# A change to a kernel

A Trainium2 kernel in Tile for eight cores. Each change is traced through the code before it is run; then its result is given, and at the end why.

## The inputs

From the reference program:

~~~python
kernel_name = 'mk_macaron_d1_jaxref_r8_591c04'
~~~

The reference program's inputs, by name, type and shape, before any split over the cores:

~~~text
L0_attn_x: bfloat16 [4, 512, 128]
L0_attn_Wa: bfloat16 [128, 16]
L0_attn_ba: bfloat16 [16]
L0_attn_We: bfloat16 [128, 16]
L0_attn_be: bfloat16 [16]
L0_attn_Wi: bfloat16 [128, 128]
L0_attn_Wo: bfloat16 [128, 128]
L0_attn_Wv: bfloat16 [128, 128]
L0_attn_Wout: bfloat16 [128, 128]
L0_attn_chi: bfloat16 [16]
L0_attn_beta_p: bfloat16 [16]
L0_attn_iv_p: bfloat16 [16]
L0_attn_ov_p: bfloat16 [16]
L0_ffn_gate_w: bfloat16 [128, 8]
L0_ffn_Wg: bfloat16 [8, 128, 256]
L0_ffn_Wu: bfloat16 [8, 128, 256]
L0_ffn_Wd: bfloat16 [8, 256, 128]
~~~

## The kernel

This version passes the check below. Lines that stand in the diff are not repeated here, as marked.

~~~python
import numpy as np
import concourse.bass as bass
import concourse.tile as tile
from concourse import mybir
from concourse.libnrt import (
    PhysicalAddress,
    get_dma_mask_from_physical,
    logical_to_physical_core_id,
    TRN2_NUM_CORES_PER_NODE as NODE,
)
BF = mybir.dt.bfloat16
F16 = mybir.dt.float16
F32 = mybir.dt.float32
# ... lines 14 to 32 stand in the diff
    for j in p:
        c16[j, 2, j ^ 4] = -1.0 if j % 8 < 4 else 1.0
    return c32, c16
def kernel(tc, ins, outs):
# ... lines 37 to 56 stand in the diff
    c16_d = nc.inline_tensor(c16_np, name="c16")
    with (
# ... lines 59 to 87 stand in the diff
        wv = cp.tile([128, 160], BF, name="wv")
        nc.sync.dma_start(out=wv[:, 0:128], in_=ins["L0_attn_Wv"][:, :])
        nc.sync.dma_start(out=wv[:, 128:144], in_=ins["L0_attn_We"][:, :])
        nc.sync.dma_start(out=wv[:, 144:160], in_=ins["L0_attn_Wa"][:, :])
# ... lines 92 to 98 stand in the diff
        for i, nm in enumerate(["L0_attn_beta_p", "L0_attn_iv_p", "L0_attn_ov_p", "L0_attn_chi"]):
            src = ins[nm][:].unsqueeze(1).unsqueeze(2).to_broadcast([16, 8, 1])
            nc.sync.dma_start(out=prm[:, i : i + 1], in_=src)
        id32 = c32[:, 0:128]
# ... lines 103 to 172 stand in the diff
                    T.matmul(lg[:, 8 * t : 8 * t + 8], lhsT=x32[:, t * 128 : (t + 1) * 128], rhs=gw[:],
                             start=True, stop=True)
                mx = wp.tile([128, 2], F32, name="mx" + nm)
                lgv = lg[:, 0:16].rearrange("p (t e) -> p t e", e=8)
                V.tensor_reduce(out=mx[:], in_=lgv, op=ALU.max, axis=AX, negate=True)
# ... lines 178 to 270 stand in the diff
                pv = ps[:, 0 : 2 * n].rearrange("p (t n) -> p t n", n=n)
                for t in range(2):
                    T.matmul(pv[:, t], lhsT=src[:, t * 128 : (t + 1) * 128], rhs=wv[:, 0:n], start=True, stop=False)
                    T.matmul(pv[:, t], lhsT=onesrow[:], rhs=brow[:, 0:n], start=False, stop=True)
                ez = wp.tile([128, 2, n - 128], F32, name=f"ez{i}")
                S.activation(out=ez[:], in_=pv[:, :, 128:n], func=AF.Exp, scale=-1.0)
# ... lines 277 to 343 stand in the diff
~~~

## The check

Each version is built for the chip and then run in the instruction-level simulator with its race detector on. The run must end, and the outputs must be finite and agree with the reference within bounds. A version can fail by a data race, a semaphore race, a deadlock, NaN or inf, wrong values, a read of memory that it has not written, or a refusal by the build. The simulator fills memory that was never written with NaN and refuses most reads of bytes that still belong to an earlier tile. Tile gives a tile its slot at its first write; tiles of one tag take their slots in the order in which the code first writes them, while other ready work may be reordered; a deadlock over slots is found when the kernel is built.

## Change 1, to the kernel above

~~~diff
--- before.py
+++ after.py
@@ -14,19 +14,18 @@
 ALU = mybir.AluOpType
 AF = mybir.ActivationFunctionType
 AX = mybir.AxisListType.X
-N_ROUNDS = 6
+N_ROUNDS = 5
 FAN = 17
 def input_shard_spec():
     return {"L0_attn_x": (("core_a", "core_b"), "hbm", None)}
 def _consts():
-    c32 = np.zeros((128, 128 + 8 + 8 + 8), np.float32)
+    p = np.arange(128)
+    c32 = np.zeros((128, 128 + 8 + 8 * N_ROUNDS), np.float32)
     c32[:, :128] = np.eye(128)
-    p = np.arange(128)
     for r in range(N_ROUNDS):
-        c32[:, 128 + r] = (p % 16 + 1) * float(FAN) ** -(r + 1)
-    for e in range(8):
-        c32[e * 16, 136 + e] = 1.0
-    c32[:, 144] = -0.5
+        step = float(FAN) ** -(r + 1)
+        c32[:, 128 + r] = -(p % 16 + 1) * step
+        c32[p, 136 + 8 * r + p // 16] = step
     c16 = np.zeros((128, 3, 128), np.float16)
     c16[:, 0] = np.eye(128)
     c16[:, 1] = (p[:, None] // 16 == p[None, :] // 16)
@@ -37,20 +36,20 @@
     nc = tc.nc
     out = outs[0]
     V, S, T, G = nc.vector, nc.scalar, nc.tensor, nc.gpsimd
-    def peer_send(cc, dst, src, sem, xor=1):
+    ET = mybir.EngineType
+    def route(arm, rank):
+        node = arm.logical - arm.logical % 8
+        pd = logical_to_physical_core_id((node + rank) % NODE, arm.node_id_4, trn_type="TRN2")
+        pa = PhysicalAddress.from_phys(pd, node_id=arm.node_id_4)
+        return pa, get_dma_mask_from_physical(arm.pa.phys, pd)
+    def peer_send(cc, dst, src, sem):
         n = None
-        for arm in tc.SwitchCoreId([mybir.EngineType.Pool], n=4 * NODE):
-            me = arm.logical % 8
-            peer = (arm.logical - me + (me ^ xor)) % NODE
-            pd = logical_to_physical_core_id(peer, arm.node_id_4, trn_type="TRN2")
-            pa = PhysicalAddress.from_phys(pd, node_id=arm.node_id_4)
-            mask = get_dma_mask_from_physical(arm.pa.phys, pd)
+        for arm in tc.SwitchCoreId([ET.Pool], n=4 * NODE):
+            pa, mask = route(arm, arm.logical % 8 ^ 1)
             k = bin(mask).count("1")
             assert n in (None, k)
             n = k
-            cc.remote_dma(
-                dst, src, remote_sem=sem, pid=pa.pnc, routing_id=pa.rid, dma_engine_mask=mask
-            )
+            cc.remote_dma(dst, src, remote_sem=sem, pid=pa.pnc, routing_id=pa.rid, dma_engine_mask=mask)
         cc.wait_inc(sem, n, acquire=[dst])
     c32_np, c16_np = _consts()
     c32_d = nc.inline_tensor(c32_np, name="c32")
@@ -59,29 +58,31 @@
         tc.sbuf_pool(name="const", bufs=1) as cp,
         tc.sbuf_pool(name="work", bufs=1) as wp,
         tc.sbuf_pool(name="rot", bufs=3) as rp,
-        tc.psum_pool(name="psA", bufs=3) as pA,
+        tc.psum_pool(name="psA", bufs=2) as pA,
+        tc.psum_pool(name="psB", bufs=1) as pB,
         tc.psum_pool(name="psM", bufs=2) as pM,
     ):
+        wrm = cp.tile([128, 512], BF, name="wrm")
+        V.memset(wrm[:], 0.0)
+        S.preload_act_table_set("natural_log_exp_and_others")
         xb = cp.tile([128, 2, 128], BF, name="xb")
-        nc.sync.dma_start(out=xb[:], in_=ins["L0_attn_x"][0].rearrange("(c p) d -> p c d", p=128))
-        c32 = cp.tile([128, 152], F32, name="c32s")
-        nc.sync.dma_start(out=c32[:], in_=c32_d[:, :])
-        c16 = cp.tile([128, 3, 128], F16, name="c16s")
-        nc.sync.dma_start(out=c16[:], in_=c16_d[:, :, :])
+        nc.sync.dma_start(out=xb[:], in_=ins["L0_attn_x"][0].rearrange("(p c) d -> p c d", c=2))
+        c32 = cp.tile([128, 136 + 8 * N_ROUNDS], F32, name="c32s")
+        nc.scalar.dma_start(out=c32[:], in_=c32_d[:, :])
         gwb = cp.tile([128, 8], BF, name="gwb")
-        nc.scalar.dma_start(out=gwb[:], in_=ins["L0_ffn_gate_w"][:, :])
+        nc.sync.dma_start(out=gwb[:], in_=ins["L0_ffn_gate_w"][:, :])
         wg = cp.tile([128, 8, 256], BF, name="wg")
         wu = cp.tile([128, 8, 256], BF, name="wu")
         wd = cp.tile([128, 8, 2, 128], BF, name="wd")
-        for q in range(2):
+        c16 = cp.tile([128, 3, 128], F16, name="c16s")
+        def load_experts(q):
             es = slice(4 * q, 4 * q + 4)
-            nc.scalar.dma_start(out=wg[:, es], in_=ins["L0_ffn_Wg"][es].rearrange("e d i -> d e i"))
+            nc.sync.dma_start(out=wg[:, es], in_=ins["L0_ffn_Wg"][es].rearrange("e d i -> d e i"))
             nc.sync.dma_start(out=wu[:, es], in_=ins["L0_ffn_Wu"][es].rearrange("e d i -> d e i"))
-        for q in range(2):
-            es = slice(4 * q, 4 * q + 4)
-            nc.scalar.dma_start(
-                out=wd[:, es], in_=ins["L0_ffn_Wd"][es].rearrange("e (p h) d -> p e h d", h=2)
-            )
+            nc.sync.dma_start(out=wd[:, es], in_=ins["L0_ffn_Wd"][es].rearrange("e (p h) d -> p e h d", h=2))
+        load_experts(0)
+        nc.sync.dma_start(out=c16[:], in_=c16_d[:, :, :])
+        load_experts(1)
         wqk = cp.tile([128, 2, 128], BF, name="wqk")
         nc.sync.dma_start(out=wqk[:, 0], in_=ins["L0_attn_Wi"][:, :])
         nc.sync.dma_start(out=wqk[:, 1], in_=ins["L0_attn_Wo"][:, :])
@@ -92,7 +93,7 @@
         wo = cp.tile([128, 128], BF, name="wo")
         nc.sync.dma_start(out=wo[:], in_=ins["L0_attn_Wout"][:, :])
         brow = cp.tile([1, 160], BF, name="brow")
-        V.memset(brow[:], 0.0)
+        G.memset(brow[:], 0.0)
         nc.sync.dma_start(out=brow[:, 128:144], in_=ins["L0_attn_be"][:].unsqueeze(0))
         nc.sync.dma_start(out=brow[:, 144:160], in_=ins["L0_attn_ba"][:].unsqueeze(0))
         prm = cp.tile([128, 4], BF, name="prm")
@@ -103,70 +104,50 @@
         id16 = c16[:, 0]
         blk = c16[:, 1]
         gw = cp.tile([128, 8], F32, name="gw")
-        V.tensor_copy(gw[:], gwb[:])
-        ones32 = cp.tile([128, 128], F32, name="ones32")
-        G.memset(ones32[:], 1.0)
         onesrow = cp.tile([1, 128], BF, name="onesrow")
         G.memset(onesrow[:], 1.0)
-        mhalf = c32[:, 144:145].to_broadcast([128, 2])
+        eps = cp.tile([128, 1], F32, name="eps")
+        G.memset(eps[:], 1e-5)
         wqkz = cp.tile([128, 2, 16, 32], BF, name="wqkz")
         G.memset(wqkz[:], 0.0)
-        G.tensor_copy(wqkz[:, :, :, 0:8], wqk[:].rearrange("p a (h i) -> p a h i", i=8))
-        sg = cp.tile([128, 4], F32, name="sgp")
-        S.activation(out=sg[:, 0:3], in_=prm[:, 0:3], func=AF.Exp, scale=-1.0)
-        S.activation(out=sg[:, 3:4], in_=prm[:, 3:4], func=AF.Tanh)
-        V.tensor_scalar(out=sg[:, 0:3], in0=sg[:, 0:3], scalar1=1.0, scalar2=None, op0=ALU.add)
-        V.reciprocal(sg[:, 0:3], sg[:, 0:3])
-        gain = cp.tile([128, 1], F32, name="gain")
-        V.tensor_mul(gain[:], sg[:, 1:2], sg[:, 2:3])
-        V.tensor_mul(gain[:], gain[:], sg[:, 3:4])
-        ang = cp.tile([128, 2], F32, name="ang")
-        V.tensor_scalar(out=ang[:, 0:1], in0=sg[:, 0:1], scalar1=-float(np.pi), scalar2=float(np.pi / 2),
-                        op0=ALU.mult, op1=ALU.add)
-        V.tensor_scalar(out=ang[:, 1:2], in0=sg[:, 0:1], scalar1=float(np.pi), scalar2=None, op0=ALU.mult)
-        cs = cp.tile([128, 2], F32, name="cs")
-        S.activation(out=cs[:], in_=ang[:], func=AF.Sin)
-        V.tensor_scalar(out=cs[:], in0=cs[:], scalar1=gain[:], scalar2=None, op0=ALU.mult)
-        rot = cp.tile([128, 128], F16, name="rotm")
-        V.tensor_scalar(out=rot[:], in0=c16[:, 2], scalar1=cs[:, 1:2], scalar2=None, op0=ALU.mult)
-        V.scalar_tensor_tensor(out=rot[:], in0=id16, scalar=cs[:, 0:1], in1=rot[:], op0=ALU.mult, op1=ALU.add)
-        wop = pM.tile([128, 512], F32, name="m", tag="m")
-        T.matmul(wop[:, 0:128], lhsT=rot[:], rhs=wo[:], start=True, stop=True)
-        woutp = cp.tile([128, 128], F16, name="woutp")
-        V.tensor_copy(woutp[:], wop[:, 0:128])
+        va = [wp.tile([128, 2, 16, 10], F16, name=f"va{i}") for i in range(2)]
+        for i in range(2):
+            G.memset(va[i][:, :, :, 9:10], 1.0)
         affo = [wp.tile([128, 2, 8], F32, name=f"affo{i}") for i in range(2)]
         xTo = wp.tile([128, 256], F16, name="xTo")
         gath = wp.tile([128, 8, 256], BF, name="gath")
-        xr = wp.tile([128, 2, 128], F32, name="x0")
-        V.tensor_copy(xr[:], xb[:])
         with tc.collective(
             replica_groups=[list(range(8))],
             shared_outs=[affo[0][:], affo[1][:], xTo[:], gath[:]],
             sems=4,
-        ) as cc:
+        ) as cc, tc.manual_schedule(engines={ET.PE, ET.Activation, ET.DVE, ET.Pool}):
+            wps = pM.tile([128, 512], F32, name="m", tag="m")
+            for _ in range(12):
+                T.matmul(wps[:], lhsT=wrm[:, 0:128], rhs=wrm[:], start=True, stop=True)
             def layernorm_T(x, nm, want32):
                 st = wp.tile([128, 2, 6], F32, name="st" + nm)
                 mv = wp.tile([128, 2, 2], F32, name="mv" + nm)
                 rs = wp.tile([128, 2], F32, name="rs" + nm)
                 for t in range(2):
                     V.bn_stats(st[:, t], x[:, t])
+                for t in range(2):
                     V.bn_aggr(mv[:, t], st[:, t])
-                V.tensor_scalar(out=rs[:], in0=mv[:, :, 1], scalar1=1e-5, scalar2=None, op0=ALU.add)
-                G.tensor_tensor(out=rs[:], in0=rs[:], in1=mhalf, op=ALU.pow)
+                S.activation(out=rs[:], in_=mv[:, :, 1], func=AF.Ln, bias=eps[:])
+                S.activation(out=rs[:], in_=rs[:], func=AF.Exp, scale=-0.5)
                 xn = wp.tile([128, 2, 128], F32, name="xn" + nm)
                 ps = pM.tile([128, 512], F32, name="m", tag="m")
                 for t in range(2):
                     V.tensor_scalar(out=xn[:, t], in0=x[:, t], scalar1=mv[:, t, 0:1], scalar2=rs[:, t : t + 1],
                                     op0=ALU.subtract, op1=ALU.mult)
                     T.transpose(ps[:, t * 128 : (t + 1) * 128], xn[:, t], id32)
-                x16 = wp.tile([128, 256], F16, name="x16" + nm)
-                V.tensor_copy(x16[:], ps[:, 0:256])
                 x32 = None
                 if want32:
                     x32 = wp.tile([128, 256], F32, name="x32" + nm)
                     S.copy(x32[:], ps[:, 0:256])
+                x16 = wp.tile([128, 256], F16, name="x16" + nm)
+                V.tensor_copy(x16[:], ps[:, 0:256])
                 return x16, x32
-            def ffn(x, nm, ao, sem):
+            def ffn(x, nm, ao, sem, after_silu):
                 x16, x32 = layernorm_T(x, nm, True)
                 lg = pM.tile([128, 512], F32, name="m", tag="m")
                 for t in range(2):
@@ -178,93 +159,169 @@
                 aff = wp.tile([128, 2, 8], F32, name="aff" + nm)
                 den = wp.tile([128, 2], F32, name="den" + nm)
                 for t in range(2):
-                    S.activation(out=aff[:, t], in_=lgv[:, t], func=AF.Exp, bias=mx[:, t : t + 1],
-                                 accum_out=den[:, t : t + 1])
+                    S.activation(out=aff[:, t], in_=lgv[:, t], func=AF.Exp, bias=mx[:, t : t + 1])
+                S.preload_act_table(AF.Silu)
+                V.tensor_reduce(out=den[:], in_=aff[:], op=ALU.add, axis=AX)
                 V.reciprocal(den[:], den[:])
                 V.tensor_tensor(out=aff[:], in0=aff[:], in1=den[:].unsqueeze(2).to_broadcast([128, 2, 8]), op=ALU.mult)
                 peer_send(cc, ao[:], aff[:], sem)
-                y = wp.tile([128, 2, 8, 128], F16, name="y" + nm)
-                yp = None
-                for e in range(8):
-                    gu = pA.tile([128, 2, 2, 256], F32, name="a", tag="a")
+                rep = wp.tile([128, 4, 8, 16], F32, name="rep" + nm)
+                V.tensor_copy(rep[:, 0:2], aff[:].unsqueeze(3).to_broadcast([128, 2, 8, 16]))
+                y = wp.tile([128, 2, 128, 8], F16, name="y" + nm)
+                gus, yps, hs = {}, {}, {}
+                def pe_gu(e):
+                    gus[e] = gu = pA.tile([128, 2, 2, 256], F32, name="a", tag="a")
                     for k, w in enumerate((wg, wu)):
                         for hf in range(2):
                             T.matmul(gu[:, k, hf], lhsT=w[:, e, hf::2], rhs=x16[:], start=True, stop=True)
+                def silu_h(e):
                     sl = rp.tile([128, 2, 256], F16, name="sl")
-                    S.activation(out=sl[:], in_=gu[:, 0], func=AF.Silu)
-                    h = rp.tile([128, 2, 256], F16, name="h")
-                    V.tensor_tensor(out=h[:], in0=sl[:], in1=gu[:, 1], op=ALU.mult)
+                    S.activation(out=sl[:], in_=gus[e][:, 0], func=AF.Silu)
+                    hs[e] = rp.tile([128, 2, 256], F16, name="h")
+                    V.tensor_tensor(out=hs[e][:], in0=sl[:], in1=gus[e][:, 1], op=ALU.mult)
+                def pe_y(e):
                     if e % 2 == 0:
-                        yp = pM.tile([128, 2, 2, 128], F32, name="m", tag="m")
+                        yps[e // 2] = pB.tile([128, 2, 2, 128], F32, name="yp", tag="y")
                     for t in range(2):
                         for hf in range(2):
-                            T.matmul(yp[:, t, e % 2], lhsT=h[:, hf, t * 128 : (t + 1) * 128], rhs=wd[:, e, hf],
+                            T.matmul(yps[e // 2][:, e % 2, t], lhsT=hs[e][:, hf, t * 128 : (t + 1) * 128], rhs=wd[:, e, hf],
                                      start=(hf == 0), stop=(hf == 1))
-                    if e % 2 == 1:
-                        S.copy(y[:, :, e - 1 : e + 1], yp[:])
-                rep = wp.tile([128, 4, 8, 16], F32, name="rep" + nm)
-                V.tensor_copy(rep[:, 0:2], aff[:].unsqueeze(3).to_broadcast([128, 2, 8, 16]))
-                V.tensor_copy(rep[:, 2:4], ao[:].unsqueeze(3).to_broadcast([128, 2, 8, 16]))
-                at = pM.tile([128, 512], F32, name="m", tag="m")
-                for t in range(4):
-                    T.transpose(at[:, t * 128 : (t + 1) * 128], rep[:, t].rearrange("p e j -> p (e j)"), id32)
-                affT = wp.tile([128, 512], F32, name="affT" + nm)
-                V.tensor_copy(affT[:], at[:])
-                lo = wp.tile([128, N_ROUNDS + 1], F32, name="lo" + nm)
-                thr = wp.tile([128, N_ROUNDS + 1], F32, name="thr" + nm)
-                bas = wp.tile([128, N_ROUNDS + 1], F32, name="bas" + nm)
+                def y_out(q):
+                    S.copy(y[:, :, :, 2 * q : 2 * q + 2].rearrange("p t d e -> p e t d"), yps[q][:])
+                lo = wp.tile([128, N_ROUNDS], F32, name="lo" + nm)
+                thr = wp.tile([128, N_ROUNDS], F32, name="thr" + nm)
+                bas = wp.tile([128, N_ROUNDS], F32, name="bas" + nm)
                 cnt = wp.tile([128, N_ROUNDS], F32, name="cnt" + nm)
-                ind = wp.tile([128, N_ROUNDS], F16, name="ind" + nm)
+                ind = wp.tile([128, N_ROUNDS], F32, name="ind" + nm)
+                ind16 = wp.tile([128, N_ROUNDS], F16, name="ind16" + nm)
                 junk = wp.tile([128, 512], BF, name="junk" + nm)
-                V.memset(lo[:, 0:1], 0.0)
-                jv = lambda r: c32[:, 128 + r : 129 + r]
-                for r in range(N_ROUNDS):
-                    step = float(FAN) ** -(r + 1)
-                    th = jv(0) if r == 0 else thr[:, r : r + 1]
-                    V.tensor_scalar(out=junk[:], in0=affT[:], scalar1=th, scalar2=0.0, op0=ALU.is_ge, op1=ALU.add,
-                                    accum_out=cnt[:, r : r + 1])
-                    V.tensor_scalar(out=ind[:, r : r + 1], in0=cnt[:, r : r + 1], scalar1=127.5, scalar2=None, op0=ALU.is_ge)
-                    jp = pM.tile([128, 512], F32, name="m", tag="m")
-                    T.matmul(jp[:, 0:1], lhsT=blk, rhs=ind[:, r : r + 1], start=True, stop=True)
-                    if r + 1 < N_ROUNDS:
-                        V.tensor_tensor(out=bas[:, r : r + 1], in0=lo[:, r : r + 1], in1=jv(r + 1), op=ALU.add)
+                G.memset(lo[:, 0:1], 0.0)
+                njv = lambda r: c32[:, 128 + r : 129 + r]
+                G.tensor_tensor(out=bas[:, 0:1], in0=lo[:, 0:1], in1=njv(1), op=ALU.add)
+                at = pB.tile([128, 512], F32, name="at", tag="at")
+                def rep_T(k):
+                    for t in (2 * k, 2 * k + 1):
+                        T.transpose(at[:, t * 128 : (t + 1) * 128], rep[:, t].rearrange("p e j -> p (e j)"), id32)
+                def count(r):
+                    th = njv(0) if r == 0 else thr[:, r : r + 1]
+                    S.activation(out=junk[:], in_=at[:], func=AF.Sign, bias=th, accum_out=cnt[:, r : r + 1])
+                tb = pM.tile([128, 512], F32, name="m", tag="m")
+                def update(r):
+                    last = r + 1 == N_ROUNDS
+                    if not last:
+                        V.tensor_scalar(out=ind16[:, r : r + 1], in0=cnt[:, r : r + 1], scalar1=-257.0, scalar2=None, op0=ALU.is_ge)
+                        jp = pM.tile([128, 512], F32, name="m", tag="m")
+                        T.matmul(jp[:, 0:1], lhsT=blk, rhs=ind16[:, r : r + 1], start=True, stop=True)
+                    V.tensor_scalar(out=ind[:, r : r + 1], in0=cnt[:, r : r + 1], scalar1=-257.0, scalar2=None, op0=ALU.is_ge)
+                    T.matmul(tb[:, 0:8], lhsT=ind[:, r : r + 1].to_broadcast([128, 128]),
+                             rhs=c32[:, 136 + 8 * r : 144 + 8 * r], start=(r == 0), stop=last)
+                    if not last:
+                        step = -(float(FAN) ** -(r + 1))
                         V.scalar_tensor_tensor(out=thr[:, r + 1 : r + 2], in0=jp[:, 0:1], scalar=step,
                                                in1=bas[:, r : r + 1], op0=ALU.mult, op1=ALU.add)
-                    V.scalar_tensor_tensor(out=lo[:, r + 1 : r + 2], in0=jp[:, 0:1], scalar=step,
-                                           in1=lo[:, r : r + 1], op0=ALU.mult, op1=ALU.add)
-                sel = wp.tile([128, 8], F32, name="sel" + nm)
-                V.tensor_scalar(out=sel[:], in0=c32[:, 136:144], scalar1=lo[:, N_ROUNDS : N_ROUNDS + 1], scalar2=None,
-                                op0=ALU.mult)
-                tb = pM.tile([128, 512], F32, name="m", tag="m")
-                T.matmul(tb[:, 0:8], lhsT=ones32[:], rhs=sel[:], start=True, stop=True)
+                        V.scalar_tensor_tensor(out=lo[:, r + 1 : r + 2], in0=jp[:, 0:1], scalar=step,
+                                               in1=lo[:, r : r + 1], op0=ALU.mult, op1=ALU.add)
+                        if r + 2 < N_ROUNDS:
+                            V.tensor_tensor(out=bas[:, r + 1 : r + 2], in0=lo[:, r + 1 : r + 2], in1=njv(r + 2), op=ALU.add)
+                pe_gu(0)
+                rep_T(0)
+                pe_gu(1)
+                silu_h(0)
+                V.tensor_copy(rep[:, 2:4], ao[:].unsqueeze(3).to_broadcast([128, 2, 8, 16]))
+                pe_y(0)
+                silu_h(1)
+                pe_gu(2)
+                rep_T(1)
+                count(0)
+                silu_h(2)
+                pe_y(1)
+                update(0)
+                pe_gu(3)
+                y_out(0)
+                count(1)
+                silu_h(3)
+                pe_y(2)
+                update(1)
+                pe_gu(4)
+                count(2)
+                silu_h(4)
+                pe_y(3)
+                update(2)
+                pe_gu(5)
+                y_out(1)
+                count(3)
+                silu_h(5)
+                pe_y(4)
+                update(3)
+                pe_gu(6)
+                count(4)
+                silu_h(6)
+                pe_y(5)
+                pe_gu(7)
+                y_out(2)
+                silu_h(7)
+                update(4)
+                after_silu()
                 w = wp.tile([128, 2, 8], F32, name="w" + nm)
                 V.tensor_tensor(out=w[:], in0=aff[:], in1=tb[:, 0:8].unsqueeze(1).to_broadcast([128, 2, 8]), op=ALU.is_ge)
-                V.tensor_tensor(out=w[:], in0=w[:], in1=aff[:], op=ALU.mult)
-                acc = pM.tile([128, 512], F32, name="m", tag="m")
-                for t in range(2):
+                w16 = wp.tile([128, 2, 8], F16, name="w16" + nm)
+                V.tensor_tensor(out=w16[:], in0=w[:], in1=aff[:], op=ALU.mult)
+                yw = wp.tile([128, 2, 128, 8], F16, name="yw" + nm)
+                for t in range(2):
+                    V.tensor_tensor(out=yw[:, t, :, 0:6], in0=y[:, t, :, 0:6],
+                                    in1=w16[:, t, 0:6].unsqueeze(1).to_broadcast([128, 128, 6]), op=ALU.mult)
+                pe_y(6)
+                pe_y(7)
+                acc = pM.tile([128, 2, 128], F32, name="m", tag="m")
+                for t in range(2):
+                    V.tensor_tensor(out=yw[:, t, :, 6:8].rearrange("p d e -> p e d"), in0=yps[3][:, :, t],
+                                    in1=w16[:, t, 6:8].unsqueeze(2).to_broadcast([128, 2, 128]), op=ALU.mult)
                     for e in range(8):
-                        dg = rp.tile([128, 128], F16, name="dg", bufs=6)
-                        V.tensor_scalar(out=dg[:], in0=id16, scalar1=w[:, t, e : e + 1], scalar2=None, op0=ALU.mult)
-                        T.matmul(acc[:, t * 128 : (t + 1) * 128], lhsT=dg[:], rhs=y[:, t, e], start=(e == 0), stop=(e == 7))
+                        T.matmul(acc[:, t], lhsT=id16, rhs=yw[:, t, :, e], start=(e == 0), stop=(e == 7))
                 return acc
-            acc = ffn(xr, "f1", affo[0], cc.sems[0])
+            def fold_wout():
+                sg = cp.tile([128, 4], F32, name="sgp")
+                S.activation(out=sg[:, 0:3], in_=prm[:, 0:3], func=AF.Exp, scale=-1.0)
+                S.activation(out=sg[:, 3:4], in_=prm[:, 3:4], func=AF.Exp, scale=-2.0)
+                G.tensor_scalar(out=sg[:], in0=sg[:], scalar1=1.0, scalar2=None, op0=ALU.add)
+                V.reciprocal(sg[:], sg[:])
+                gain = cp.tile([128, 1], F32, name="gain")
+                ang = cp.tile([128, 2], F32, name="ang")
+                G.tensor_scalar(out=ang[:, 0:1], in0=sg[:, 0:1], scalar1=-float(np.pi), scalar2=float(np.pi / 2),
+                                op0=ALU.mult, op1=ALU.add)
+                G.tensor_scalar(out=ang[:, 1:2], in0=sg[:, 0:1], scalar1=float(np.pi), scalar2=None, op0=ALU.mult)
+                G.tensor_scalar(out=sg[:, 3:4], in0=sg[:, 3:4], scalar1=2.0, scalar2=-1.0, op0=ALU.mult, op1=ALU.add)
+                G.tensor_mul(gain[:], sg[:, 1:2], sg[:, 2:3])
+                G.tensor_mul(gain[:], gain[:], sg[:, 3:4])
+                cs = cp.tile([128, 2], F32, name="cs")
+                S.activation(out=cs[:], in_=ang[:], func=AF.Sin)
+                S.preload_act_table_set("natural_log_exp_and_others")
+                G.tensor_scalar(out=cs[:], in0=cs[:], scalar1=gain[:], scalar2=None, op0=ALU.mult)
+                rot = cp.tile([128, 2, 128], F16, name="rotm")
+                G.tensor_scalar(out=rot[:, 0], in0=c16[:, 2], scalar1=cs[:, 1:2], scalar2=None, op0=ALU.mult)
+                G.tensor_scalar(out=rot[:, 1], in0=id16, scalar1=cs[:, 0:1], scalar2=None, op0=ALU.mult)
+                return rot
+            xr = wp.tile([128, 2, 128], F32, name="x0")
+            V.tensor_copy(xr[:], xb[:])
+            V.tensor_copy(gw[:], gwb[:])
+            G.tensor_copy(wqkz[:, :, :, 0:8], wqk[:].rearrange("p a (h i) -> p a h i", i=8))
+            rots = []
+            acc = ffn(xr, "f1", affo[0], cc.sems[0], lambda: rots.append(fold_wout()))
             x1 = wp.tile([128, 2, 128], F32, name="x1")
-            V.scalar_tensor_tensor(out=x1[:].rearrange("p t d -> p (t d)"), in0=acc[:, 0:256], scalar=0.5,
-                                   in1=xr[:].rearrange("p t d -> p (t d)"), op0=ALU.mult, op1=ALU.add)
+            for t in range(2):
+                V.scalar_tensor_tensor(out=x1[:, t], in0=acc[:, t], scalar=0.5, in1=xr[:, t], op0=ALU.mult, op1=ALU.add)
             xT, _ = layernorm_T(x1, "at", False)
             peer_send(cc, xTo[:], xT[:], cc.sems[1])
             qT = wp.tile([128, 4, 256], F16, name="qT")
             kT = [wp.tile([128, 4, 256], F16, name=f"kT{i}") for i in range(2)]
-            va = [wp.tile([128, 2, 16, 10], F16, name=f"va{i}") for i in range(2)]
             apr = wp.tile([128, 2, 16], F32, name="apr")
-            for i in range(2):
-                G.memset(va[i][:, :, :, 9:10], 1.0)
-            def project(dst, which, src, eng):
+            def project(dst, which, src, cpy):
                 ps = pA.tile([128, 4, 256], F32, name="a", tag="a")
                 for g in range(4):
                     T.matmul(ps[:, g], lhsT=wqkz[:, which, 4 * g : 4 * g + 4].rearrange("p h i -> p (h i)"), rhs=src,
                              start=True, stop=True)
-                eng(dst[:], ps[:])
+                for g in (0, 2):
+                    cpy(dst[:, g : g + 2], ps[:, g : g + 2])
             def values(i, src):
                 n = 160 if i == 0 else 144
                 ps = pM.tile([128, 512], F32, name="m", tag="m")
@@ -277,67 +334,97 @@
                 V.tensor_scalar(out=ez[:], in0=ez[:], scalar1=1.0, scalar2=None, op0=ALU.add)
                 ex = wp.tile([128, 2, 16], F32, name=f"ex{i}")
                 V.reciprocal(ex[:], ez[:, :, 0:16])
-                if i == 0:
-                    V.tensor_scalar(out=apr[:], in0=ez[:, :, 16:32], scalar1=1e-8, scalar2=None, op0=ALU.mult)
                 for t in range(2):
                     V.tensor_tensor(out=va[i][:, t, :, 0:8],
                                     in0=pv[:, t, 0:128].rearrange("p (h d) -> p h d", d=8),
                                     in1=ex[:, t].unsqueeze(2).to_broadcast([128, 16, 8]), op=ALU.mult)
                 G.tensor_copy(va[i][:, :, :, 8], ex[:])
+                if i == 0:
+                    G.tensor_scalar(out=apr[:], in0=ez[:, :, 16:32], scalar1=1e-8, scalar2=None, op0=ALU.mult)
             project(qT, 0, xT[:], V.tensor_copy)
             project(kT[0], 1, xT[:], S.copy)
+            av = pB.tile([128, 2, 16, 16], F32, name="av", tag="y")
+            units = [(i, pr) for i in range(2) for pr in range(8)]
+            sps = {}
+            def scores(u):
+                i, pr = units[u]
+                sps[u] = sp = pA.tile([128, 2, 2, 256], F32, name="a", tag="a")
+                for kt in range(2):
+                    for z in range(2):
+                        hd = 2 * pr + z
+                        g, r = hd // 4, hd % 4
+                        rows = slice(32 * r, 32 * r + 32)
+                        T.matmul(sp[:, z, kt], lhsT=kT[i][rows, g, kt * 128 : (kt + 1) * 128], rhs=qT[rows, g],
+                                 start=True, stop=True, tile_position=(32 * r, 0))
+            def attend(u):
+                i, pr = units[u]
+                pe = rp.tile([128, 2, 2, 256], BF, name="pe")
+                S.activation(out=pe[:], in_=sps[u][:], func=AF.Exp, scale=float(1.0 / np.sqrt(8.0)))
+                return pe
+            def weigh(u, pe):
+                i, pr = units[u]
+                for z in range(2):
+                    hd = 2 * pr + z
+                    for kt in range(2):
+                        for qt in range(2):
+                            T.matmul(av[:, qt, hd, 0:10], lhsT=pe[:, z, kt, qt * 128 : (qt + 1) * 128],
+                                     rhs=va[i][:, kt, hd], start=(u == 0 and z == kt == qt == 0), stop=True,
+                                     skip_group_check=True)
+            scores(0)
             values(0, xT)
-            av = pM.tile([128, 2, 16, 16], F32, name="m", tag="m")
-            first = True
-            for i in range(2):
-                if i == 1:
+            scores(1)
+            pend = None
+            for u in range(16):
+                pe = attend(u)
+                if u == 1:
                     project(kT[1], 1, xTo[:], V.tensor_copy)
                     values(1, xTo)
-                for pr in range(8):
-                    sp = pA.tile([128, 2, 2, 256], F32, name="a", tag="a")
-                    for kt in range(2):
-                        for z in range(2):
-                            hd = 2 * pr + z
-                            g, r = hd // 4, hd % 4
-                            rows = slice(32 * r, 32 * r + 32)
-                            T.matmul(sp[:, z, kt], lhsT=kT[i][rows, g, kt * 128 : (kt + 1) * 128], rhs=qT[rows, g],
-                                     start=True, stop=True, tile_position=(32 * r, 0))
-                    pe = rp.tile([128, 2, 2, 256], BF, name="pe")
-                    S.activation(out=pe[:], in_=sp[:], func=AF.Exp, scale=float(1.0 / np.sqrt(8.0)))
-                    for z in range(2):
-                        hd = 2 * pr + z
-                        for kt in range(2):
-                            for qt in range(2):
-                                T.matmul(av[:, qt, hd, 0:10], lhsT=pe[:, z, kt, qt * 128 : (qt + 1) * 128],
-                                         rhs=va[i][:, kt, hd], start=first, stop=True, skip_group_check=True)
-                                first = False
+                weigh(u, pe)
+                if u + 2 < 16:
+                    scores(u + 2)
+                if u == 4:
+                    rot = rots[0]
+                    V.tensor_tensor(out=rot[:, 0], in0=rot[:, 0], in1=rot[:, 1], op=ALU.add)
+                    wop = pM.tile([128, 512], F32, name="m", tag="m")
+                    T.matmul(wop[:, 0:128], lhsT=rot[:, 0], rhs=wo[:], start=True, stop=True)
+                    woutp = cp.tile([128, 128], F16, name="woutp")
+                    V.tensor_copy(woutp[:], wop[:, 0:128])
             dn = wp.tile([128, 2, 16], F32, name="dn")
             V.tensor_tensor(out=dn[:], in0=apr[:], in1=av[:, :, :, 9], op=ALU.mult)
             V.tensor_tensor(out=dn[:], in0=dn[:], in1=av[:, :, :, 8], op=ALU.add)
             V.reciprocal(dn[:], dn[:])
             o = wp.tile([128, 2, 16, 8], F16, name="o")
+            oTp = pM.tile([128, 256], F16, name="m2", tag="m")
+            oT = wp.tile([128, 256], F16, name="oT")
+            ao = pM.tile([128, 512], F32, name="m", tag="m")
+            x2 = wp.tile([128, 2, 128], F32, name="x2")
             for t in range(2):
                 V.tensor_tensor(out=o[:, t], in0=av[:, t, :, 0:8], in1=dn[:, t].unsqueeze(2).to_broadcast([128, 16, 8]),
                                 op=ALU.mult)
-            oTp = pM.tile([128, 256], F16, name="m2", tag="m")
-            for t in range(2):
                 T.transpose(oTp[:, t * 128 : (t + 1) * 128], o[:, t].rearrange("p h d -> p (h d)"), id16)
-            oT = wp.tile([128, 256], F16, name="oT")
             V.tensor_copy(oT[:], oTp[:])
-            ao = pM.tile([128, 512], F32, name="m", tag="m")
             for t in range(2):
                 T.matmul(ao[:, t * 128 : (t + 1) * 128], lhsT=oT[:, t * 128 : (t + 1) * 128], rhs=woutp[:], start=True, stop=True)
-            x2 = wp.tile([128, 2, 128], F32, name="x2")
-            V.tensor_tensor(out=x2[:].rearrange("p t d -> p (t d)"), in0=ao[:, 0:256],
-                            in1=x1[:].rearrange("p t d -> p (t d)"), op=ALU.add)
-            acc = ffn(x2, "f2", affo[1], cc.sems[2])
+                V.tensor_tensor(out=x2[:, t], in0=ao[:, t * 128 : (t + 1) * 128], in1=x1[:, t], op=ALU.add)
+            acc = ffn(x2, "f2", affo[1], cc.sems[2], lambda: None)
             xf = wp.tile([128, 256], BF, name="xf")
-            V.scalar_tensor_tensor(out=xf[:], in0=acc[:, 0:256], scalar=0.5,
-                                   in1=x2[:].rearrange("p t d -> p (t d)"), op0=ALU.mult, op1=ALU.add)
-            inc = cc.remote_dma_broadcast_einops(gath[:], xf[:], remote_sem=cc.sems[3], repeat="R p f -> S p R f")
-            cc.wait_inc(cc.sems[3], inc, acquire=[gath[:]])
+            for t in range(2):
+                V.scalar_tensor_tensor(out=xf[:, t * 128 : (t + 1) * 128], in0=acc[:, t], scalar=0.5, in1=x2[:, t],
+                                       op0=ALU.mult, op1=ALU.add)
+            n_eng = 8
+            for arm in tc.SwitchCoreId([ET.Pool], n=4 * NODE):
+                me = arm.logical % 8
+                if me == 0:
+                    G.tensor_copy(gath[:, 0], xf[:])
+                    cc.wait_inc(cc.sems[3], 7 * n_eng, acquire=[gath[:]])
+                else:
+                    pa, mask = route(arm, 0)
+                    eng = [i for i in range(16) if mask >> i & 1][:n_eng]
+                    assert len(eng) == n_eng
+                    cc.remote_dma(gath[:, me], xf[:], remote_sem=cc.sems[3], pid=pa.pnc, routing_id=pa.rid,
+                                  dma_engine_mask=sum(1 << i for i in eng))
         for q, eng in ((0, nc.sync), (1, nc.scalar)):
             eng.dma_start(
-                out=out[2 * q : 2 * q + 2].rearrange("b (h c p) d -> p (b h) c d", h=2, c=2),
-                in_=gath[:, 4 * q : 4 * q + 4].rearrange("p r (c d) -> p r c d", c=2),
+                out=out[2 * q : 2 * q + 2].rearrange("b (h p c) d -> p (b h) (c d)", h=2, c=2),
+                in_=gath[:, 4 * q : 4 * q + 4],
             )
~~~

### Trace

1. The hunks, in order.
   - Constants: `N_ROUNDS` 6 to 5; `c32` becomes [128, 176], with negative thresholds and step columns.
   - `peer_send` now uses `route`.
   - Pools: `pA` bufs 2, new `pB` bufs 1, `pM` bufs 2; token layout becomes `(p c)`; the DMAs are reordered.
   - Setup: `eps`, early `va` memsets, `manual_schedule`, warm-up matmuls, layernorm by Ln and Exp.
   - `ffn`: hand-interleaved experts and rounds, `Sign` counting, `tb` accumulated over rounds, `yw` combine.
   - `fold_wout` moves Wout folding to Pool and later; the attention loop runs two units ahead.
   - Tail: seven cores send to rank 0, 8 engines each, on `cc.sems[3]`; the output layout matches the new tokens.

2. PSUM size. A `gu` or `sp` tile is 2·2·256·4 = 4096 bytes, two banks; two slots make 4. `pB` has tags `y` and `at`, one 2 KiB bank each, so 2. `pM` has 2. The sum is 8, the full PSUM by the Trainium skill's PSUM page. It fits exactly.

3. Tag `y` with one slot. PE order is `pe_y(0)`, `pe_y(1)`, `pe_y(2)`. `yps[1]` is first written in `pe_y(2)` and needs `y_out(0)` on ACT. Could ACT be stuck before it? ACT runs silu 0, silu 1, `count(0)`, silu 2, `y_out(0)`. Silu 2 needs `pe_gu(2)` and `y_out(0)` needs `pe_y(1)`; both precede `pe_y(2)` on PE. The middle case is the same: `y_out(1)` needs `pe_y(3)` and precedes `pe_y(4)`. Last: `y_out(2)` needs `pe_y(5)` and precedes `pe_y(6)`. `av` then takes the slot after the DVE reads of `yps[3]`. No cycle.

4. Tag `a`. `pe_gu(2)` reuses the slot of `gu(0)`, freed by silu and the multiply for 0. `pe_gu(7)` needs silu 5, recorded earlier. In attention, `scores(2)` needs `attend(0)`. The projection of `kT[1]` at u = 1 needs `attend(1)`. If `scores(3)` takes the slot of `scores(2)`, it waits for `attend(2)`, which needs only `scores(2)` and the ACT work before it. That work includes the Exp of `values(1)`, whose matmuls precede `scores(3)`. It closes.

5. Tag `m` in `ffn`. `jp(0)` is written first, then `tb`, which stays until `w`. `jp(1)`, `jp(2)` and `jp(3)` share the other slot, each freed by the `thr` and `lo` reads of its own `update`. `acc` then needs `jp(3)` released or `tb` released by `w`; both are recorded before it and neither waits on `acc`. In the projection tail, `oTp` and `ao` take two slots after `wop` is copied.

6. Count arithmetic. `Sign` of value minus threshold summed over 512 gives 2k − 512 without ties: k = 128 gives −256, k = 127 gives −258. The comparison with −257 separates them. One tie on top of 127 greater values gives 127 − 384 = −257, accepted, as `is_ge` would count it. `thr` holds negative thresholds: `njv` is negative, `step` in `update` is negative, `bas` = `lo` + `njv(r+1)`. Round 0 uses `njv(0)`, round 4 uses `thr[:, 4:5]`, written in `update(3)`. `bas[:, 3]` is made in `update(2)`, since 2 + 2 < 5. Every index has its writer.

7. `tb`: lhsT is `ind` broadcast to 128 columns, and rhs holds `step` at column p // 16, so column e receives step times that expert's passed tests, with `start` only at r = 0. No other group uses the bank. Five rounds resolve 17^-5, about 7e-7, so only an unusually close pair at the cutoff could change selection.

8. Combine. `y` has layout t, d, e; `y_out` writes `p e t d` from `yps[:, e, t]`, which agrees. Columns 0:6 come from `y`, 6:8 from `yps[3]`, so all eight planes of `yw` are written before the matmuls. `acc[:, 1]` starts after group 0 ended, so clearing bank bits drops no partial sum.

9. Bank sharing between engines: DVE reads `ao` half 0 while PE may write half 1 in one bank. The Trainium skill's PSUM page calls such overlap a collision. Tile records bank-level dependencies, and a manual order does not remove its semaphores. In `scores`, `z` picks both the bank and the row tile, so row tiles do not share a bank within a unit.

10. `fold_wout`: exp(−2x), plus 1, reciprocal, times 2 minus 1 is tanh. Angles lie in [−π/2, π/2] and [0, π]. Pool touches only SBUF here. `rot[:, 0]` + `rot[:, 1]` restores the earlier sum before `wop`.

11. Exchange. Pool sends, then waits; DVE's copy of `ao` waits behind it. The h multiply for expert 0 precedes that copy. Each peer's send depends on nothing later on the other core. `va` column 8 is copied on Pool after the `xTo` wait; the peer's `xT` send precedes all that, so this delays and does not lock.

12. Tail. On rank 0, `gath[:, 0]` is local and ranks 1 to 7 fill slots 1 to 7. Seven sends of 8 engines give 56 = `7 * n_eng`, the only wait on `sems[3]`. Fewer increments leave the wait unmet, so no early pass exists. Slots are disjoint.

13. Does every core have a filled `gath` for the final DMA? On ranks 1 to 7 no line writes the local `gath`, yet `eng.dma_start(... in_=gath ...)` runs there too. Those cores' `out` would receive unwritten data. Whether their outputs count is not in the printed lines: the output specification is not shown. Rank 0's output is complete and ordered by `acquire=[gath[:]]`.

14. Layout. Token 2p + c goes in by `(p c)` and comes out by `(h p c)`, and merging b with h has equal strides. Attention and counting do not depend on key order.

15. Forecast: slots, counts, semaphores and indices close. The riskiest new access is the final read of `gath` on ranks 1 to 7; on rank 0 the line `cc.wait_inc(cc.sems[3], 7 * n_eng, acquire=[gath[:]])` closes it. If outputs of every core were judged, NaN would be the first sign. A pass is the likelier result.

Verdict before the run: it passes the check (chance of passing: 66 in 100).

### Result

The version read memory that it had not written, or went out of bounds.

~~~text
concourse.bass_interp.WorkerFailure: Worker process crashed during simulation: 2 (exit code 1), 5 (exit code 1), 6 (exit code 1), 7 (exit code 1), 8 (exit code 1)
Worker 2 raised RuntimeError: Attempt to read data for sbuf tensor gath_164 (id: 28) accessed memory that's uninitialized
(The other workers' errors are in this exception's `raised`, and on stderr.)
~~~

## Trying a fix

Step 13 found this fault. Worker 2's message names `gath_164`, the `gath` of its closing `eng.dma_start`; 5, 6, 7 and 8 crashed too. Each core stores its own `gath`, so the repair must deliver all eight slices everywhere; zero-filling would only hide wrong rows.

~~~diff
--- before.py
+++ after.py
@@ -412,16 +412,6 @@
                 V.scalar_tensor_tensor(out=xf[:, t * 128 : (t + 1) * 128], in0=acc[:, t], scalar=0.5, in1=x2[:, t],
                                        op0=ALU.mult, op1=ALU.add)
-            n_eng = 8
-            for arm in tc.SwitchCoreId([ET.Pool], n=4 * NODE):
-                me = arm.logical % 8
-                if me == 0:
-                    G.tensor_copy(gath[:, 0], xf[:])
-                    cc.wait_inc(cc.sems[3], 7 * n_eng, acquire=[gath[:]])
-                else:
-                    pa, mask = route(arm, 0)
-                    eng = [i for i in range(16) if mask >> i & 1][:n_eng]
-                    assert len(eng) == n_eng
-                    cc.remote_dma(gath[:, me], xf[:], remote_sem=cc.sems[3], pid=pa.pnc, routing_id=pa.rid,
-                                  dma_engine_mask=sum(1 << i for i in eng))
+            inc = cc.remote_dma_broadcast_einops(gath[:], xf[:], remote_sem=cc.sems[3], repeat="R p f -> S p R f")
+            cc.wait_inc(cc.sems[3], inc, acquire=[gath[:]])
         for q, eng in ((0, nc.sync), (1, nc.scalar)):
             eng.dma_start(
~~~

The broadcast pushes each core's `xf` into its slot on all eight cores, and the final reads wait for the full count through `acquire=[gath[:]]`. The shape of `xf` and the rank order match the new output layout. No tile is added. What remains is the broadcast's behaviour under `manual_schedule`, a race at an earlier exchange, and wrong values from five rounds that the crash hid. The broadcast form worked before the change, so a pass is likely. Chance of passing: 83 in 100.

The patched version passed the check.

The run confirms that the patched version passes the simulator check; it was not run on a chip. The patch cures the fault: every core's `gath` gets eight slices before the output DMA. It gives up the sends to rank 0 only, with their 8 engines each. "the repair must deliver all eight slices everywhere" is not shown: no printed line says whose outputs are compared. The change's other hunks were not tested one by one.

## Why change 1 failed

The deciding rule is the stated check, which lists a read of memory never written as a failure. It applies on each core, before any output is compared.

Before the change, `remote_dma_broadcast_einops` wrote `gath` on all eight cores, and `acquire=[gath[:]]` held the two output DMAs until those bytes had landed. With arms that send to rank 0 only, the wait supplies no bytes elsewhere: `cc.wait_inc` only declares a count, and the join pads the other arms up to rank 0's.

On a chip the failing code would copy whatever bytes that SBUF holds into the outputs of ranks 1 to 7 and leave rank 0's alone; no chip run is shown.

The trace in hindsight. Step 13 reached the fault, then assumed that the verdict depends on whether those cores' outputs count. The printed check lists a read of memory not written as a failure by itself, so the read fails before any comparison.

Step 15 repeated the error: a pass was called likelier, and NaN was named as the first sign, although the refusal of the read comes first. Rank 0's `acquire=[gath[:]]` closes nothing for the seven other cores.

Step 11 is also false: "Pool sends, then waits", and `va` column 8 "after the `xTo` wait". `cc.wait_inc` holds no engine by default; later accesses to the `acquire=` buffer wait. So `V.tensor_copy(rep[:, 2:4], ao[:]...)` waits on `affo`'s count, and the copy into `va[0]` does not wait on `xTo`. The copy into `va[1]` does, but only through its data, since `values(1, xTo)` computes `ex` from `xTo`. Step 12 left out that the other arms are padded to 56.

To carry over. When a broadcast to all cores becomes sends to one rank, check on each other rank who writes the buffer that code after the switch still reads. A DMA's read of SBUF never written fails this check whether or not that rank's output is compared.
